# Decoder kernel: two batch slots hosted beside the last attention batch, two finished after it, and the residual bias adds spread over the Pool engine's steps

A Trainium2 kernel in raw Bass, reviewed for correctness before it was run.

## The reference

~~~python
import numpy as np
import jax
import jax.numpy as jnp
def _softmax(x, axis=-1):
    return jax.nn.softmax(x, axis=axis)
def _gelu(x):
    return jax.nn.gelu(x, approximate=True)
def _silu(x):
    return jax.nn.silu(x)
def _sigmoid(x):
    return jax.nn.sigmoid(x)
def _layernorm(x, axis=-1, eps=1e-05):
    m = jnp.mean(x, axis=axis, keepdims=True)
    v = jnp.var(x, axis=axis, keepdims=True)
    return (x - m) / jnp.sqrt(v + eps)
def _scatter_add(tgt, idx, src, axis=0):
    return tgt.at[idx].add(src)
def _segment_sum(src, seg, n):
    return jax.ops.segment_sum(src, seg, n)
kernel_name = 'mk_decoder_preln_d1_seqx_r8_1fac6d'
def setup_inputs(seed: int=0):
    np.random.seed(seed)
    _w = jnp.asarray
    def _rec_inputs():
        import jax
        import jax.numpy as jnp
        _rk = jax.random.key(seed)
        x = 0.0002417 + 0.9998 * jax.random.normal(jax.random.fold_in(_rk, 1), (4, 512, 128), jnp.float32)
        _lenS = 512 - jax.random.randint(jax.random.fold_in(_rk, 7), (4,), 0, max(1, 512 // 4) + 1, jnp.int32)
        _lenS2 = 77 - jax.random.randint(jax.random.fold_in(_rk, 8), (4,), 0, max(1, 77 // 4) + 1, jnp.int32)
        _ctx_1024P = jax.random.normal(jax.random.fold_in(_rk, 11), (4, 16, 128), jnp.float32)
        _ctx_1024c = jax.random.dirichlet(jax.random.fold_in(_rk, 511), 0.3 * jnp.ones((16,), jnp.float32), (4, 77))
        _ctx_1024t = jnp.einsum('bsk,bkd->bsd', _ctx_1024c, _ctx_1024P)
        _ctx_1024t = _ctx_1024t * jax.lax.rsqrt(jnp.mean(jnp.square(_ctx_1024t)) + 1e-12) * 0.953939
        ctx_1024 = 7.22013e-05 + 1.00017 * (_ctx_1024t + 0.3 * jax.random.normal(jax.random.fold_in(_rk, 611), (4, 77, 128), jnp.float32))
        return (x, ctx_1024)
    x, ctx_1024 = _rec_inputs()
    def _L0_attn_setup():
        import jax, jax.numpy as jnp
        import numpy as np
        B, N, D_IN, D_OUT, H = (2, 256, 128, 128, 16)
        HEAD_DIM = D_OUT // H
        key = jax.random.key(seed)
        ks = jax.random.split(key, 8)
        s = 0.02
        return {'x': jax.random.normal(ks[0], (B, N, D_IN), dtype=jnp.float32), 'Wq': jax.random.normal(ks[1], (D_IN, D_OUT), dtype=jnp.float32) * s, 'Wk': jax.random.normal(ks[2], (D_IN, D_OUT), dtype=jnp.float32) * s, 'Wv': jax.random.normal(ks[3], (D_IN, D_OUT), dtype=jnp.float32) * s, 'Wo': jax.random.normal(ks[4], (D_OUT, D_OUT), dtype=jnp.float32) * s, 'bo': jnp.zeros((D_OUT,), dtype=jnp.float32), 'w': jax.random.uniform(ks[5], (H,), dtype=jnp.float32), 'v': jax.random.uniform(ks[6], (H,), dtype=jnp.float32)}
    _L0_attn_all = _L0_attn_setup()
    _L0_attn_in = {k: v for k, v in _L0_attn_all.items() if k in ('Wq', 'Wk', 'Wv', 'Wo', 'bo', 'w', 'v')}
    del _L0_attn_all
    def _L0_xattn_setup():
        import jax, jax.numpy as jnp
        import numpy as np
        D_MODEL = 128
        B, S = (4, 256)
        key = jax.random.key(seed)
        ks = jax.random.split(key, 10)
        s = 1.0 / np.sqrt(D_MODEL)
        return {'k': jax.random.normal(ks[0], (B, S, D_MODEL), jnp.float32), 'v': jax.random.normal(ks[1], (B, S, D_MODEL), jnp.float32), 'q': jax.random.normal(ks[2], (B, S, D_MODEL), jnp.float32), 'Wk': jax.random.normal(ks[3], (D_MODEL, D_MODEL), jnp.float32) * s, 'Wv': jax.random.normal(ks[4], (D_MODEL, D_MODEL), jnp.float32) * s, 'bv': jnp.zeros((D_MODEL,), jnp.float32), 'Wq': jax.random.normal(ks[5], (D_MODEL, D_MODEL), jnp.float32) * s, 'bq': jnp.zeros((D_MODEL,), jnp.float32), 'Wo': jax.random.normal(ks[6], (D_MODEL, D_MODEL), jnp.float32) * s, 'bo': jnp.zeros((D_MODEL,), jnp.float32)}
    _L0_xattn_all = _L0_xattn_setup()
    _L0_xattn_in = {k: v for k, v in _L0_xattn_all.items() if k in ('Wk', 'Wv', 'bv', 'Wq', 'bq', 'Wo', 'bo')}
    del _L0_xattn_all
    def _L0_ffn_setup():
        import jax, jax.numpy as jnp
        import numpy as np
        MICRO_BATCHES = 2
        TOP_K = 2
        NUM_EXPERTS = 8
        B, S, D = (4, 512, 128)
        H = 4 * D
        key = jax.random.key(seed)
        ks = jax.random.split(key, 8)
        s = 0.02
        return {'x': jax.random.normal(ks[0], (B, S, D), jnp.float32), 'ln_scale': jnp.ones((D,), jnp.float32), 'ln_bias': jnp.zeros((D,), jnp.float32), 'attn_w': jax.random.normal(ks[1], (D, D), jnp.float32) * s, 'attn_b': jnp.zeros((D,), jnp.float32), 'gate_w': jax.random.normal(ks[2], (NUM_EXPERTS, D), jnp.float32) * s, 'w1': jax.random.normal(ks[3], (NUM_EXPERTS, D, H), jnp.float32) * s, 'b1': jnp.zeros((NUM_EXPERTS, H), jnp.float32), 'w2': jax.random.normal(ks[4], (NUM_EXPERTS, H, D), jnp.float32) * s, 'b2': jnp.zeros((NUM_EXPERTS, D), jnp.float32), 'next_w': jax.random.normal(ks[5], (D, D), jnp.float32) * s, 'next_b': jnp.zeros((D,), jnp.float32)}
    _L0_ffn_all = _L0_ffn_setup()
    _L0_ffn_in = {k: v for k, v in _L0_ffn_all.items() if k in ('ln_scale', 'ln_bias', 'attn_w', 'attn_b', 'gate_w', 'w1', 'b1', 'w2', 'b2', 'next_w', 'next_b')}
    del _L0_ffn_all
    return {'x': x, 'ctx_1024': ctx_1024, 'L0_attn_Wq': _L0_attn_in['Wq'], 'L0_attn_Wk': _L0_attn_in['Wk'], 'L0_attn_Wv': _L0_attn_in['Wv'], 'L0_attn_Wo': _L0_attn_in['Wo'], 'L0_attn_bo': _L0_attn_in['bo'], 'L0_attn_w': _L0_attn_in['w'], 'L0_attn_v': _L0_attn_in['v'], 'L0_xattn_Wk': _L0_xattn_in['Wk'], 'L0_xattn_Wv': _L0_xattn_in['Wv'], 'L0_xattn_bv': _L0_xattn_in['bv'], 'L0_xattn_Wq': _L0_xattn_in['Wq'], 'L0_xattn_bq': _L0_xattn_in['bq'], 'L0_xattn_Wo': _L0_xattn_in['Wo'], 'L0_xattn_bo': _L0_xattn_in['bo'], 'L0_ffn_ln_scale': _L0_ffn_in['ln_scale'], 'L0_ffn_ln_bias': _L0_ffn_in['ln_bias'], 'L0_ffn_attn_w': _L0_ffn_in['attn_w'], 'L0_ffn_attn_b': _L0_ffn_in['attn_b'], 'L0_ffn_gate_w': _L0_ffn_in['gate_w'], 'L0_ffn_w1': _L0_ffn_in['w1'], 'L0_ffn_b1': _L0_ffn_in['b1'], 'L0_ffn_w2': _L0_ffn_in['w2'], 'L0_ffn_b2': _L0_ffn_in['b2'], 'L0_ffn_next_w': _L0_ffn_in['next_w'], 'L0_ffn_next_b': _L0_ffn_in['next_b']}
def reference(x, ctx_1024, L0_attn_Wq, L0_attn_Wk, L0_attn_Wv, L0_attn_Wo, L0_attn_bo, L0_attn_w, L0_attn_v, L0_xattn_Wk, L0_xattn_Wv, L0_xattn_bv, L0_xattn_Wq, L0_xattn_bq, L0_xattn_Wo, L0_xattn_bo, L0_ffn_ln_scale, L0_ffn_ln_bias, L0_ffn_attn_w, L0_ffn_attn_b, L0_ffn_gate_w, L0_ffn_w1, L0_ffn_b1, L0_ffn_w2, L0_ffn_b2, L0_ffn_next_w, L0_ffn_next_b):
    import jax
    import jax.numpy as jnp
    def _L0_attn_ref(x, Wq, Wk, Wv, Wo, bo, w, v):
        import jax, jax.numpy as jnp
        import numpy as np
        B, N, D_IN, D_OUT, H = (2, 256, 128, 128, 16)
        HEAD_DIM = D_OUT // H
        b, n, _ = x.shape
        h = w.shape[0]
        hd = Wq.shape[1] // h
        def proj(W):
            return (x @ W).reshape(b, n, h, hd).transpose(0, 2, 1, 3)
        q, k, val = (proj(Wq), proj(Wk), proj(Wv))
        pos = jnp.arange(n)
        R = jnp.abs(pos[:, None] - pos[None, :]).astype(x.dtype)
        wv = w[:, None, None]
        vv = v[:, None, None]
        R_hat = (1.0 + jnp.exp(vv)) / (1.0 + jnp.exp(vv - wv * R))
        scores = jax.nn.relu(jnp.einsum('bhqd,bhkd->bhqk', q, k)) * R_hat[None]
        causal = jnp.triu(jnp.ones((n, n), dtype=bool), k=1)
        scores = jnp.where(causal[None, None], -jnp.inf, scores)
        attn = jax.nn.softmax(scores / np.sqrt(hd).astype(x.dtype), axis=-1)
        ctx = jnp.einsum('bhqk,bhkd->bhqd', attn, val)
        ctx = ctx.transpose(0, 2, 1, 3).reshape(b, n, h * hd)
        return ctx @ Wo + bo
    def _L0_xattn_ref(k, v, q, Wk, Wv, bv, Wq, bq, Wo, bo):
        import jax, jax.numpy as jnp
        import numpy as np
        D_MODEL = 128
        B, S = (4, 256)
        kp = jnp.einsum('bsd,ed->bse', k, Wk)
        vp = jnp.einsum('bsd,ed->bse', v, Wv) + bv
        qp = jnp.einsum('bsd,ed->bse', q, Wq) + bq
        scale = 1.0 / jnp.sqrt(jnp.float32(kp.shape[-1]))
        scores = jnp.einsum('bqd,bkd->bqk', qp, kp) * scale
        probs = jax.nn.softmax(scores, axis=-1)
        ctx = jnp.einsum('bqk,bkd->bqd', probs, vp)
        return jnp.einsum('bqd,ed->bqe', ctx, Wo) + bo
    def _L0_ffn_ref(x, ln_scale, ln_bias, attn_w, attn_b, gate_w, w1, b1, w2, b2, next_w, next_b):
        import jax, jax.numpy as jnp
        import numpy as np
        MICRO_BATCHES = 2
        TOP_K = 2
        NUM_EXPERTS = 8
        B, S, D = (4, 512, 128)
        H = 4 * D
        b, s, d = x.shape
        flat = x.reshape(b * s, d)
        mu = jnp.mean(flat, axis=-1, keepdims=True)
        var = jnp.mean((flat - mu) ** 2, axis=-1, keepdims=True)
        xn = (flat - mu) * jax.lax.rsqrt(var + 1e-05) * ln_scale + ln_bias
        x_attn = xn @ attn_w.T + attn_b + flat
        logits = x_attn @ gate_w.T
        _vals, _idx = jax.lax.top_k(logits, TOP_K)
        e = w1.shape[0]
        n = b * s // (MICRO_BATCHES * e)
        xe = x_attn.reshape(MICRO_BATCHES, e, n, d)
        h = jax.nn.gelu(jnp.einsum('mend,edh->menh', xe, w1) + b1[None, :, None, :], approximate=False)
        eo = jnp.einsum('menh,ehd->mend', h, w2) + b2[None, :, None, :]
        eo = eo.reshape(b * s, d)
        out = jax.nn.gelu(eo @ next_w.T + next_b, approximate=False)
        return out.reshape(b, s, d)
    x = x + _L0_attn_ref(_layernorm(x, axis=-1), L0_attn_Wq, L0_attn_Wk, L0_attn_Wv, L0_attn_Wo, L0_attn_bo, L0_attn_w, L0_attn_v)
    x = x + _L0_xattn_ref(ctx_1024, ctx_1024, _layernorm(x, axis=-1), L0_xattn_Wk, L0_xattn_Wv, L0_xattn_bv, L0_xattn_Wq, L0_xattn_bq, L0_xattn_Wo, L0_xattn_bo)
    x = x + _L0_ffn_ref(_layernorm(x, axis=-1), L0_ffn_ln_scale, L0_ffn_ln_bias, L0_ffn_attn_w, L0_ffn_attn_b, L0_ffn_gate_w, L0_ffn_w1, L0_ffn_b1, L0_ffn_w2, L0_ffn_b2, L0_ffn_next_w, L0_ffn_next_b)
    return x
_drawn_inputs = setup_inputs
def setup_inputs(seed=0):
    import zlib
    import numpy as np
    out = dict(_drawn_inputs(seed))
    spreads = {'L0_attn_bo': (0.0, 0.334),
     'L0_xattn_bv': (0.0, 0.284),
     'L0_xattn_bq': (0.0, 1.034),
     'L0_xattn_bo': (0.0, 0.393),
     'L0_ffn_ln_scale': (1.0, 0.6),
     'L0_ffn_ln_bias': (0.0, 0.8),
     'L0_ffn_attn_b': (0.0, 0.8),
     'L0_ffn_b1': (0.0, 0.8),
     'L0_ffn_b2': (0.0, 0.8),
     'L0_ffn_next_b': (0.0, 0.8)}
    factors = {'L0_attn_Wq': 8.0,
     'L0_attn_Wk': 8.0,
     'L0_attn_Wv': 8.0,
     'L0_attn_Wo': 8.0,
     'L0_attn_w': 8.0,
     'L0_attn_v': 8.0,
     'L0_ffn_attn_w': 8.0,
     'L0_ffn_w1': 8.0,
     'L0_ffn_w2': 8.0,
     'L0_ffn_next_w': 5.122}
    for name, (base, spread) in spreads.items():
        noise = np.random.default_rng([zlib.crc32(name.encode()), seed]).standard_normal(out[name].shape)
        drawn = base * np.exp(spread * noise) if base else spread * noise
        out[name] = jnp.asarray(drawn.astype(out[name].dtype))
    for name, factor in factors.items():
        out[name] = (out[name] * factor).astype(out[name].dtype)
    return out
~~~

## The kernel before

This version passed the check below.

Parts that the change does not touch are left out, as marked.

~~~python
from contextlib import ExitStack
import concourse.bass as bass
from concourse import mybir
ALU = mybir.AluOpType
ACT = mybir.ActivationFunctionType
AX = mybir.AxisListType
F32 = mybir.dt.float32
BF16 = mybir.dt.bfloat16
P = 128
LN_EPS = 1e-5
Q_PART = (0, 0, 0, 1, 1, 2)
K_PART = (0, 1, 2, 0, 1, 0)
SLOTS = len(Q_PART)
ROW_B1, ROW_B2, ROW_XBQ, ROW_LN_SCALE, ROW_LN_BIAS, ROW_ATTN_B, VEC_ROWS = 0, 32, 40, 41, 42, 43, 44
def decoder_kernel(nc, x, ctx_1024, L0_attn_Wq, L0_attn_Wk, L0_attn_Wv, L0_attn_Wo, L0_attn_bo, L0_attn_w,
                   L0_attn_v, L0_xattn_Wk, L0_xattn_Wv, L0_xattn_bv, L0_xattn_Wq, L0_xattn_bq, L0_xattn_Wo,
                   L0_xattn_bo, L0_ffn_ln_scale, L0_ffn_ln_bias, L0_ffn_attn_w, L0_ffn_attn_b, L0_ffn_w1,
                   L0_ffn_b1, L0_ffn_w2, L0_ffn_b2, L0_ffn_next_w, L0_ffn_next_b, out):
    B, N, D = x.shape
    H = L0_attn_w.shape[0]
    HD = D // H
    CL = ctx_1024.shape[1]
    E, _, FF = L0_ffn_w1.shape
    QT = N // P
    T = B * QT
    FC = FF // P
    HG = 4
    G = H // HG
    UNITS = G * QT
    STEPS = UNITS * HG
    VW = HD + 1
    MB = T // E
    STRIP = N + P
    PAIRS = E // QT
    BATCH_OF = [m * PAIRS + p for p in range(PAIRS) for m in range(MB)]
    ZS = 8
    SCORE_SCALE = 1.0 / float(HD) ** 0.5
    X_SCALE = 1.0 / float(D) ** 0.5
    FRONT = ("stats", "norm", "turn", "q", "k", "v", "parts")
    SIDE = ("vectors", "weights", "weights2", "context", "xkeys", "xvalues")
    STAGES = ("context", "context_turn", "attn_out", "xnorm", "xnorm_turn", "xquery", "xscore", "xprob_turn", "xcontext",
              "xout", "flat", "fnorm", "fnorm_turn", "xattn")
    SPARE = 7
    assert D == P and T % E == 0 and HG * 32 == P and PAIRS * MB == B and MB == 2
    with ExitStack() as ctx:
        def sb(name, shape, dt=F32):
            return ctx.enter_context(nc.sbuf_tensor(name, shape, dt))
        def sem(name):
            return ctx.enter_context(nc.semaphore(name))
        strip_dram = nc.dram_tensor("strip_scratch", [H, STRIP], F32, kind="Internal").ap()
        stack_dram = nc.dram_tensor("stack_scratch", [B, 2, H, HD, SLOTS, N], BF16, kind="Internal").ap()
        bank = ctx.enter_context(nc.psum_tensor("bank", [P, 8, 512], F32))
        ident = sb("ident", [P, P])
        res = sb("res", [P, T, D])
        norm = sb("norm", [P, T, D])
        flat = sb("flat", [P, T, D])
# ... lines 57 to 79 left out
        XWK, XWV, XWQ, XWO, FAW, FNW = range(6)
# ... lines 81 to 107 left out
        y_out = gate[:, 7:8, :].rearrange("p a (c n) -> p (a c) n", c=2)
        ld_x = [sem(f"ld_x{b}") for b in range(B)]
        ld_hw, ld_proj, ld_vec, ld_raw, ld_bc, ld_ctx, ld_wo, ld_ffn = (
            sem(n) for n in ("ld_hw", "ld_proj", "ld_vec", "ld_raw", "ld_bc", "ld_ctx", "ld_wo", "ld_ffn"))
        pool_step, dve_step, act_step = sem("pool_step"), sem("dve_step"), sem("act_step")
        ident_ready, dist_ready, e_ready, strip_ready = (
            sem(n) for n in ("ident_ready", "dist_ready", "e_ready", "strip_ready"))
        negw_ready = sem("negw_ready")
        strip_written = sem("strip_written")
        gate_loaded = [sem(f"gate_loaded{g}") for g in range(G)]
        ln_stats, ln_rstd, ln_done = ([sem(f"{n}{k}") for k in range(4)] for n in ("ln_stats", "ln_rstd", "ln_done"))
        xnT_psum, xnT_ready = sem("xnT_psum"), sem("xnT_ready")
        qk_psum, qk_hi, qk_res, qk_mid, qk_lo = (
            sem(n) for n in ("qk_psum", "qk_hi", "qk_res", "qk_mid", "qk_lo"))
        v_psum, v_ready = sem("v_psum"), sem("v_ready")
        side_psum, side_ready = sem("side_psum"), sem("side_ready")
        biased = sem("biased")
        stack_written = sem("stack_written")
        stack_loaded = [sem(f"stack_loaded{g}") for g in range(G)]
        v_copied, o_zero = sem("v_copied"), sem("o_zero")
        AHEAD = 5
        score_ready, rectified, gated, shifted_even, shifted_odd, turned, exped, masked, pv_done, o_copied, o_turned, ctx_saved = (
            sem(n) for n in ("score_ready", "rectified", "gated", "shifted_even", "shifted_odd", "turned", "exped", "masked", "pv_done",
                             "o_copied", "o_turned", "ctx_saved"))
        d_psum = {name: sem(f"psum_{name}") for name in STAGES}
        d_out = {name: sem(f"out_{name}") for name in STAGES}
        dve_passed, pool_passed = sem("dve_passed"), sem("pool_passed")
        xmax_ready = sem("xmax_ready")
        up_psum, hid_ready, down_psum, eo_ready, next_psum, pre_ready, act_ready, y_ready = (
            sem(n) for n in ("up_psum", "hid_ready", "down_psum", "eo_ready", "next_psum", "pre_ready",
                             "act_ready", "y_ready"))
        y_stored = [sem("y_stored0"), sem("y_stored1")]
        x_v = x.rearrange("b (q p) d -> b p q d", p=P)
        out_v = out.rearrange("b (q p) d -> q p b d", p=P)
        res_v = res[:, :, :].rearrange("p (b q) d -> p b q d", q=QT)
        def steps():
            for s in range(STEPS):
                u = s // HG
                yield s, u, u // QT, u % QT, (u // QT) * HG + s % HG
        def wait_batch(eng, signal, b, per_batch, k):
            if isinstance(b, int) and b * per_batch + k <= 0:
                return
            eng.wait_ge(signal, b * per_batch + k)
        def hold(eng, passed):
            eng.sem_inc(passed, 1)
        ACT_DELAY, DVE_DELAY, POOL_DELAY = -2, 2, 1
        def front_bank(name, b):
            return SPARE if b else {"turn": 3, "q": 4, "k": 5, "v": SPARE}[name]
        def stage_banks(b):
            return (bank[:, SPARE, :], bank[:, SPARE, :]) if b < B - 1 else (bank[:, 0, :], bank[:, 1, :])
        def spread(items, first, every):
            return [(first + int(i * every), item) for i, item in enumerate(items)]
        BESIDE = {
            0: spread([(name, b) for b in range(1, B) for name in FRONT] + [(name, None) for name in SIDE]
                      + [("bias", b) for b in range(B)], 1, 1.9),
            B - 1: spread([(name, b) for name in STAGES for b in range(B - 1)], 4, 1.38),
        }
        def beside(b, s, delay):
            if isinstance(b, int):
                for at, item in BESIDE.get(b, []):
                    if min(max(at + delay, 0), STEPS - 1) == s:
                        yield item
        def after_attention():
            tick = 0
            for i, name in enumerate(STAGES):
                yield "stage", name
                if i % 3 == 2 and tick < QT:
                    yield "tick", tick
                    tick += 1
# ... lines 177 to 181 left out
        def _(sp):
            sp.dma_start(res[:, 0:QT, :], x_v[BATCH_OF[0]]).then_inc(ld_x[0], 16)
            sp.dma_start(hw[:, 0:1], L0_attn_w.rearrange("(h o) -> h o", o=1)).then_inc(ld_hw, 16)
            sp.dma_start(hw[:, 1:2], L0_attn_v.rearrange("(h o) -> h o", o=1)).then_inc(ld_hw, 16)
            for dst, src in ((wq, L0_attn_Wq), (wk, L0_attn_Wk), (wv, L0_attn_Wv)):
                sp.dma_start(dst[:, :], src).then_inc(ld_proj, 16)
            for b in range(1, B):
                sp.dma_start(res[:, b * QT:(b + 1) * QT, :], x_v[BATCH_OF[b]]).then_inc(ld_x[b], 16)
            def write_stack(b):
                sp.wait_ge(qk_lo, b * 2 + 2)
# ... lines 192 to 230 left out
            for dst, src in ((bo_b, L0_attn_bo), (bv_b, L0_xattn_bv), (xbo_b, L0_xattn_bo),
                             (nb_b, L0_ffn_next_b)):
                sp.dma_start(dst[:, :], bass.AP(tensor=src.tensor, offset=0, ap=[[0, P], [1, D]])
                             ).then_inc(ld_bc, 16)
            sp.dma_start(wo[:, :], L0_attn_Wo).then_inc(ld_wo, 16)
            with sp.Fori(1, B) as b:
                write_stack(b)
                for g in range(G):
                    sp.wait_ge(score_ready, b * STEPS - STEPS + (g + 1) * QT * HG)
                    read_stack(b, g)
            sp.dma_start(w1[:, :, :], L0_ffn_w1.rearrange("e d f -> d e f")).then_inc(ld_ffn, 16)
# ... lines 242 to 249 left out
        def _(pool):
            pool.memset(ident[:, :], 0.0).then_inc(pool_step, 1)
            pool.memset(mhalf[:, :], -0.5)
            pool.iota(dist, pattern=[[1, N]], base=0, channel_multiplier=0,
                      allow_small_or_imprecise_dtypes=True).then_inc(dist_ready, 1)
            pool.wait_ge(pool_step, 1)
            pool.affine_select(out=ident[:, :], in_=ident[:, :], compare_op=ALU.not_equal, fill=1.0, base=0,
                               pattern=[[-1, P]], channel_multiplier=1).then_inc(ident_ready, 1)
            steps_done = [1]
            def layer_norm_rstd(k, b):
                ts = slice(b * QT, (b + 1) * QT)
                pool.wait_ge(ln_stats[k], b + 1)
                pool.tensor_scalar(rstd[:, ts], mv[:, ts, 1], LN_EPS, 1.0, ALU.add, ALU.mult
                                   ).then_inc(pool_step, 1)
                steps_done[0] += 1
                pool.wait_ge(pool_step, steps_done[0])
                pool.tensor_tensor(rstd[:, ts], rstd[:, ts], mhalf[:, :], ALU.pow).then_inc(ln_rstd[k], 1)
            def low_part(i):
                b, qk = i // 2, i % 2
                pool.wait_ge(qk_mid, i + 1)
                pool.tensor_tensor(parts[:, b, qk, 2, :], residue[:, i % 2, :], parts[:, b, qk, 1, :],
                                   ALU.subtract).then_inc(qk_lo, 1)
            def front(name, b):
                if name == "stats":
                    layer_norm_rstd(0, b)
                elif name == "v":
                    low_part(2 * b)
                elif name == "parts":
                    low_part(2 * b + 1)
                elif name == "bias":
                    if b == 0:
                        pool.wait_ge(ld_bc, 64)
                    pool.wait_ge(ln_done[0], b + 1)
                    for t in range(b * QT, (b + 1) * QT):
                        pool.tensor_tensor(res[:, t, :], res[:, t, :], bo_b[:, :], ALU.add).then_inc(biased, 1)
            def stage(name, b):
                if name == "attn_out":
                    layer_norm_rstd(1, b)
                elif name == "xnorm_turn":
                    pool.wait_ge(ln_done[1], b + 1)
                    for t in range(b * QT, (b + 1) * QT):
                        pool.tensor_tensor(res[:, t, :], res[:, t, :], xbo_b[:, :], ALU.add).then_inc(biased, 1)
                elif name == "xout":
                    layer_norm_rstd(2, b)
                elif name == "flat":
                    layer_norm_rstd(3, b)
            for name in FRONT:
                front(name, 0)
            def mask(b, u):
                if isinstance(b, int) and b * UNITS + u < 0:
                    return
                qt = u % QT
                wait_batch(pool, exped, b, STEPS, HG * (u + 1))
                hold(pool, pool_passed)
                diag = probT[:, (u % 2) * HG:(u % 2) * HG + HG, qt * P:(qt + 1) * P]
                pool.affine_select(out=diag, in_=diag, compare_op=ALU.is_ge, fill=0.0, base=0,
                                   pattern=[[0, HG], [1, P]], channel_multiplier=-1).then_inc(masked, 1)
            def batch(b):
                for s, u, g, qt, h in steps():
                    n = (qt + 1) * P
                    if s % (QT * HG) == 0:
                        pool.wait_ge(v_ready, b + 1)
                        wait_batch(pool, pv_done, b, UNITS, (g + 1) * QT - UNITS)
                        hs = slice(g * HG, (g + 1) * HG)
                        pool.tensor_copy(v_cur[:, :, hs, :].rearrange("p k h w -> p k (h w)"),
                                         v_all[:, b, :, hs, :].rearrange("p k h w -> p k (h w)")
                                         ).then_inc(v_copied, 1)
                    if s % 2 == 1:
                        pool.wait_ge(gated, b * STEPS + s + 1)
                        hold(pool, pool_passed)
                        pool.tensor_scalar(zbuf[:, s % ZS, 0:n], zbuf[:, s % ZS, 0:n], -1.0,
                                           rowmax[:, s % ZS:s % ZS + 1], ALU.mult, ALU.add
                                           ).then_inc(shifted_odd, 1)
                    if s % HG == 1:
                        mask(b, u - 1)
                    for name, slot in beside(b, s, POOL_DELAY):
                        (front if b == 0 else stage)(name, slot)
            batch(0)
            with pool.Fori(1, B - 1) as b:
                batch(b)
            batch(B - 1)
            mask(B, -1)
            for what, which in after_attention():
                if what == "stage":
                    stage(which, B - 1)
        @block.scalar
        def _(act):
            def o_copy(b, u):
                if isinstance(b, int) and b * UNITS + u < 0:
                    return
                wait_batch(act, pv_done, b, UNITS, u + 1)
                wait_batch(act, o_turned, b, UNITS, u - 1)
                nc.scalar.copy(o_sb[:, u % 2, :], bank[:, 6, 0:P]).then_inc(o_copied, 1)
            def ctx_save(b, u):
                if isinstance(b, int) and b * UNITS + u < 0:
                    return
                tile = b * QT + u % QT if u >= 0 else b * QT - QT + u % QT
                g = u % UNITS // QT
                wait_batch(act, o_turned, b, UNITS, u + 1)
# ... lines 349 to 354 left out
            act.wait_ge(dist_ready, 1)
            nc.scalar.activation(dist, dist, ACT.Exp, bias=hw[:, 1:2], scale=hw[:, 2:3]
                                 ).then_inc(e_ready, 1)
            def high(i):
# ... lines 359 to 364 left out
            def front(name, b):
# ... lines 366 to 375 left out
                elif name in SIDE[:5]:
# ... lines 377 to 381 left out
                    act.wait_ge(side_psum, n + 1)
                    nc.scalar.copy(dst, bank[:, SPARE, 0:cols]).then_inc(side_ready, 1)
            def stage(name, b):
                low, high = stage_banks(b)
                if name in ("context_turn", "xnorm_turn", "xcontext"):
                    act.wait_ge(d_psum[name], b + 1)
                    nc.scalar.copy(featA[:, b, :], low).then_inc(d_out[name], 1)
                elif name == "xquery":
                    act.wait_ge(d_psum[name], b + 1)
                    nc.scalar.activation(featB[:, b, :], high, ACT.Identity,
                                         bias=vecT[:, ROW_XBQ:ROW_XBQ + 1]).then_inc(d_out[name], 1)
                elif name == "xscore":
                    act.wait_ge(xmax_ready, b + 1)
# ... lines 395 to 405 left out
                elif name == "xattn":
                    act.wait_ge(d_psum[name], b + 1)
                    nc.scalar.activation(xat[:, b, :], high, ACT.Identity,
                                         bias=vecT[:, ROW_ATTN_B:ROW_ATTN_B + 1]).then_inc(d_out[name], 1)
            for name in FRONT:
                front(name, 0)
            def rectify(b, s):
                n = (s // HG % QT + 1) * P
                act.wait_ge(score_ready, b * STEPS + s + 1)
                nc.scalar.activation(bank[:, s % 4, 0:n], bank[:, s % 4, 0:n], ACT.Relu).then_inc(rectified, 1)
            def batch(b, last_batch):
                for s, u, g, qt, h in steps():
                    n = (qt + 1) * P
                    if s % 2 == 0:
                        if s + AHEAD < STEPS:
                            rectify(b, s + AHEAD)
                        elif not last_batch:
                            rectify(b + 1, s + AHEAD - STEPS)
                    act.wait_ge(turned, b * STEPS + s + 1)
                    if s % HG == 0:
                        wait_batch(act, pv_done, b, UNITS, u - 1)
                    nc.scalar.activation(probT[:, (u % 2) * HG + s % HG, 0:n], bank[:, 4 + s % 2, 0:n],
                                         ACT.Exp, scale=-1.0 if s % 2 else 1.0).then_inc(exped, 1)
                    if s % HG == 2:
                        o_copy(b, u - 1)
                    if s % HG == 0:
                        ctx_save(b, u - 2)
                    for name, slot in beside(b, s, ACT_DELAY):
                        (front if b == 0 else stage)(name, slot)
            for s in range(1, AHEAD, 2):
                rectify(0, s)
# ... lines 437 to 443 left out
            def tick(i):
                if i < E:
                    if i >= 2:
                        act.wait_ge(down_psum, i - 1)
                    for c in range(FC):
                        act.wait_ge(up_psum, i * FC + c // 2 * 2 + 2)
                        nc.scalar.activation(hid[:, (i % 2) * FC + c, :],
                                             bank[:, 4 + c // 2, (c % 2) * MB * P:(c % 2 + 1) * MB * P], ACT.Gelu,
                                             bias=vecT[:, ROW_B1 + i * FC + c:ROW_B1 + i * FC + c + 1]
                                             ).then_inc(hid_ready, 1)
                if 2 <= i < E + 2:
                    act.wait_ge(pre_ready, i - 1)
                    if i >= 4:
                        act.wait_ge(y_ready, i - 3)
                    nc.scalar.activation(act_out[:, i % 2, :], pre[:, i % 2, :], ACT.Gelu).then_inc(act_ready, 1)
            for what, which in after_attention():
                if what == "stage":
                    stage(which, B - 1)
                else:
                    tick(which)
        @block.vector
        def _(dve):
            chain = [0]
            def link(ins):
                chain[0] += 1
                ins.then_inc(dve_step, 1)
                dve.wait_ge(dve_step, chain[0])
            def layer_norm_stats(k, b):
                for q in range(QT):
                    last = dve.bn_stats(stats[:, q, :], res[:, b * QT + q, :] if k < 3 else flat[:, b * QT + q, :])
                link(last)
                for q in range(QT):
# ... lines 476 to 478 left out
            def layer_norm_apply(k, b):
                src, dst = (res, norm) if k < 2 else (res, flat) if k == 2 else (flat, norm)
                dve.wait_ge(ln_rstd[k], b + 1)
                for q in range(QT):
                    t = b * QT + q
                    last = dve.tensor_scalar(dst[:, t, :], src[:, t, :], mv[:, t, 0:1], rstd[:, t:t + 1],
                                             ALU.subtract, ALU.mult)
                last.then_inc(ln_done[k], 1)
            dve.memset(strip[:, 0:P - 1], 0.0)
            dve.memset(strip[:, STRIP - 1:STRIP], 0.0)
# ... lines 489 to 500 left out
            def front(name, b):
# ... lines 502 to 518 left out
                elif name == "xvalues":
                    dve.wait_ge(side_psum, 6)
                    dve.wait_ge(ld_bc, 64)
                    dve.tensor_tensor(vp[:, :, :], bank[0:CL, SPARE, :].rearrange("p (b d) -> p b d", d=D),
                                      bv_b[0:CL, :].rearrange("p (o d) -> p o d", o=1).to_broadcast([CL, B, D]),
                                      ALU.add).then_inc(side_ready, 1)
            def stage(name, b):
                ts = slice(b * QT, (b + 1) * QT)
                low, high = stage_banks(b)
                if name == "context":
                    dve.wait_ge(ctx_saved, (b + 1) * UNITS)
                    link(dve.reciprocal(ctx_rec[:, ts, :], ctx_sum[:, ts, :, HD]))
                    dve.tensor_tensor(norm[:, ts, :].rearrange("p t (h w) -> p (t h) w", w=HD),
                                      ctx_sum[:, ts, :, 0:HD].rearrange("p t h w -> p (t h) w"),
                                      ctx_rec[:, ts, :].rearrange("p t (h o) -> p (t h) o", o=1
                                                                  ).to_broadcast([P, QT * H, HD]),
                                      ALU.mult).then_inc(d_out[name], 1)
                elif name == "attn_out":
                    dve.wait_ge(d_psum[name], b + 1)
                    dve.wait_ge(biased, T)
                    link(dve.tensor_tensor(res[:, ts, :], high.rearrange("p (t d) -> p t d", d=D),
                                           res[:, ts, :], ALU.add))
                    layer_norm_stats(1, b)
                elif name == "xnorm":
                    layer_norm_apply(1, b)
                elif name == "xscore":
                    dve.wait_ge(d_psum[name], b + 1)
                    link(dve.tensor_reduce(xmax[:, ts], low.rearrange("p (t k) -> p t k", k=P)[:, :, 0:CL],
                                           AX.X, ALU.max))
                    dve.tensor_scalar(xmax[:, ts], xmax[:, ts], -X_SCALE, None, ALU.mult
                                      ).then_inc(xmax_ready, 1)
                elif name == "xprob_turn":
                    dve.wait_ge(d_psum[name], b + 1)
                    dve.tensor_copy(xprobT[:, b, :], high[0:CL, :]).then_inc(d_out[name], 1)
                elif name == "xout":
                    dve.wait_ge(d_out["xscore"], b + 1)
                    link(dve.reciprocal(xrec[:, ts], xsum[:, ts]))
                    dve.wait_ge(biased, T + (b + 1) * QT)
                    dve.wait_ge(d_psum[name], b + 1)
                    for q in range(QT):
                        t = b * QT + q
                        last = dve.scalar_tensor_tensor(out=res[:, t, :], in0=high[:, q * P:(q + 1) * P],
                                                        scalar=xrec[:, t:t + 1], in1=res[:, t, :],
                                                        op0=ALU.mult, op1=ALU.add)
                    link(last)
                    layer_norm_stats(2, b)
                elif name == "flat":
                    layer_norm_apply(2, b)
                    dve.wait_ge(ln_done[2], b + 1)
                    layer_norm_stats(3, b)
                elif name == "fnorm":
# ... lines 570 to 572 left out
            def shift(b, s):
                n = (s // HG % QT + 1) * P
                wait_batch(dve, gated, b, STEPS, s + 1)
                dve.tensor_scalar(zbuf[:, s % ZS, 0:n], zbuf[:, s % ZS, 0:n], 0.0, rowmax[:, s % ZS:s % ZS + 1],
                                  ALU.max, ALU.subtract).then_inc(shifted_even, 1)
            def batch(b):
                for s, u, g, qt, h in steps():
                    n = (qt + 1) * P
                    if isinstance(b, int) and b == 0 and s % (QT * HG) == 0:
                        dve.wait_ge(gate_loaded[g], 16)
                    wait_batch(dve, turned, b, STEPS, s - ZS + 1)
                    if s % 2 == 1:
                        dve.wait_ge(rectified, b * (STEPS // 2) + s // 2 + 1)
                    else:
                        dve.wait_ge(score_ready, b * STEPS + s + 1)
                    hold(dve, dve_passed)
                    dve.tensor_tensor_reduce(zbuf[:, s % ZS, 0:n], bank[:, s % 4, 0:n],
                                             gate[:, h, 0:n][:, ::-1], 1.0, 0.0, ALU.mult, ALU.max,
# ... lines 591 to 593 left out
                    for name, slot in beside(b, s, DVE_DELAY):
                        (front if b == 0 else stage)(name, slot)
            batch(0)
            with dve.Fori(1, B - 1) as b:
                batch(b)
            batch(B - 1)
            def tick(i):
                if 2 <= i < E + 2:
# ... lines 602 to 605 left out
                    dve.tensor_tensor(pre[:, f % 2, :].rearrange("p (m d) -> p m d", d=D),
                                      bank[:, 7, 0:MB * D].rearrange("p (m d) -> p m d", d=D),
                                      nb_b[:, :].rearrange("p (o d) -> p o d", o=1).to_broadcast([P, MB, D]),
                                      ALU.add).then_inc(pre_ready, 1)
                if i >= 3:
                    f = i - 3
# ... lines 612 to 614 left out
                    dve.tensor_tensor(y_out[:, f % 2, :].rearrange("p (m d) -> p m d", d=D),
                                      act_out[:, f % 2, :].rearrange("p (m d) -> p m d", d=D),
                                      res_v[:, f // QT * MB:(f // QT + 1) * MB, f % QT, :], ALU.add
                                      ).then_inc(y_ready, 1)
                if 1 <= i < E + 1:
                    f = i - 1
                    dve.wait_ge(down_psum, f + 1)
                    if f >= 2:
                        dve.wait_ge(next_psum, f - 1)
                    dve.tensor_scalar(eo[:, f % 2, :], bank[:, 6, 0:MB * P],
                                      vecT[:, ROW_B2 + f:ROW_B2 + f + 1], None, ALU.add).then_inc(eo_ready, 1)
            for what, which in after_attention():
                if what == "stage":
                    stage(which, B - 1)
                else:
                    tick(which)
        @block.tensor
        def _(pe):
            mm, turn = nc.tensor.matmul, nc.tensor.transpose
            pe.wait_ge(ident_ready, 1)
            pe.wait_ge(ld_proj, 48)
            def front(name, b):
                if name == "turn":
                    pe.wait_ge(ln_done[0], b + 1)
                    if b:
                        pe.wait_ge(v_ready, b)
# ... lines 641 to 644 left out
                elif name in ("q", "k"):
                    pe.wait_ge(xnT_ready, b + 1)
                    if b and name == "k":
                        pe.wait_ge(qk_res, 2 * b + 1)
                    mm(bank[:, front_bank(name, b), :], (wq if name == "q" else wk)[:, :], featA[:, b, :],
                       start=True, stop=True).then_inc(qk_psum, 1)
                elif name == "v":
# ... lines 652 to 657 left out
                elif name in SIDE:
                    n = SIDE.index(name)
                    if n:
                        pe.wait_ge(side_ready, n)
                    if name == "vectors":
                        pe.wait_ge(v_ready, B)
                        pe.wait_ge(ld_vec, 96)
                        last = turn(bank[:, SPARE, 0:VEC_ROWS], vecs[:, :], ident[0:VEC_ROWS, 0:VEC_ROWS])
                    elif name == "weights":
                        pe.wait_ge(ld_raw, 96)
                        for i in range(4):
                            last = turn(bank[:, SPARE, i * P:(i + 1) * P], raw_w[:, i, :], ident[:, :])
                    elif name == "weights2":
                        for i in range(2):
                            last = turn(bank[:, SPARE, i * P:(i + 1) * P], raw_w[:, 4 + i, :], ident[:, :])
                    elif name == "context":
                        pe.wait_ge(ld_ctx, 16 * B)
                        for i in range(B):
                            last = turn(bank[:, SPARE, i * CL:(i + 1) * CL], ctx_in[:, i, :], ident[0:CL, 0:CL])
                    elif name == "xkeys":
                        last = mm(bank[:, SPARE, 0:B * CL], wT[:, XWK, :],
                                  ctxT[:, :, :].rearrange("p b s -> p (b s)"), start=True, stop=True)
                    elif name == "xvalues":
                        for i in range(B):
                            last = mm(bank[0:CL, SPARE, i * P:(i + 1) * P], ctxT[:, i, :], wT[:, XWV, :],
                                      start=True, stop=True)
                    last.then_inc(side_psum, 1)
            read_out = dict(d_out, attn_out=ln_stats[1], xout=ln_stats[2])
            bank_user = [None]
            def stage(name, b):
                if name in ("context", "xnorm", "flat", "fnorm"):
                    return
                low, high = stage_banks(b)
                tiles = [(slice(q * P, (q + 1) * P), b * QT + q) for q in range(QT)]
                if b < B - 1:
                    if bank_user[0]:
                        pe.wait_ge(read_out[bank_user[0][0]], bank_user[0][1] + 1)
                    bank_user[0] = (name, b)
                if name in ("context_turn", "xnorm_turn", "fnorm_turn"):
                    pe.wait_ge({"context_turn": d_out["context"], "xnorm_turn": ln_done[1],
                                "fnorm_turn": ln_done[3]}[name], b + 1)
                    for cols, t in tiles:
                        last = turn(low[:, cols], norm[:, t, :], ident[:, :])
                elif name == "attn_out":
                    if b == 0:
                        pe.wait_ge(ld_wo, 16)
                    pe.wait_ge(d_out["context_turn"], b + 1)
                    for cols, t in tiles:
                        last = mm(high[:, cols], featA[:, b, cols], wo[:, :], start=True, stop=True)
                elif name == "xquery":
                    pe.wait_ge(d_out["xnorm_turn"], b + 1)
                    last = mm(high, wT[:, XWQ, :], featA[:, b, :], start=True, stop=True)
                elif name == "xscore":
# ... lines 711 to 736 left out
            LAG = 2
            def scores(b, s):
                _, u, g, qt, h = plan[s]
                n, i, j = (qt + 1) * P, h % 2, h // 2
                if s % (QT * HG) == 0:
                    pe.wait_ge(stack_loaded[g], b * 64 + 64)
                wait_batch(pe, gated, b, STEPS, s - 3)
                r = slice(64 * i, 64 * i + SLOTS * HD)
                mm(bank[:, s % 4, 0:n], qk_stack[r, 0, j, qt * P:(qt + 1) * P], qk_stack[r, 1, j, 0:n],
                   start=True, stop=True).then_inc(score_ready, 1)
            def turn_step(b, s):
                if isinstance(b, int) and b * STEPS + s < 0:
                    return
                qt = s // HG % QT
                wait_batch(pe, shifted_odd if s % 2 else shifted_even, b, STEPS // 2, s // 2 + 1)
                wait_batch(pe, exped, b, STEPS, s - 1)
                for k in range(qt + 1):
                    last = turn(bank[:, 4 + s % 2, k * P:(k + 1) * P], zbuf[:, s % ZS, k * P:(k + 1) * P],
# ... lines 755 to 800 left out
            def tick(i):
                if i < E:
# ... lines 803 to 806 left out
                    for c in range(FC):
                        if i >= 1 and c % 2 == 0:
                            pe.wait_ge(hid_ready, (i - 1) * FC + c + 2)
                        mm(bank[:, 4 + c // 2, (c % 2) * MB * P:(c % 2 + 1) * MB * P], w1[:, i, c * P:(c + 1) * P],
# ... lines 811 to 820 left out
                    last.then_inc(next_psum, 1)
                if 1 <= i < E + 1:
                    f = i - 1
                    if f >= 1:
                        pe.wait_ge(eo_ready, f)
                    for c in range(FC):
                        pe.wait_ge(hid_ready, f * FC + c + 1)
                        last = mm(bank[:, 6, 0:MB * P], w2[:, f, c, :], hid[:, (f % 2) * FC + c, :],
                                  start=(c == 0), stop=(c == FC - 1))
                    last.then_inc(down_psum, 1)
            for what, which in after_attention():
                if what == "stage":
                    stage(which, B - 1)
                else:
                    tick(which)
_INS = ['x', 'ctx_1024', 'L0_attn_Wq', 'L0_attn_Wk', 'L0_attn_Wv', 'L0_attn_Wo', 'L0_attn_bo', 'L0_attn_w',
        'L0_attn_v', 'L0_xattn_Wk', 'L0_xattn_Wv', 'L0_xattn_bv', 'L0_xattn_Wq', 'L0_xattn_bq', 'L0_xattn_Wo',
        'L0_xattn_bo', 'L0_ffn_ln_scale', 'L0_ffn_ln_bias', 'L0_ffn_attn_w', 'L0_ffn_attn_b', 'L0_ffn_w1',
        'L0_ffn_b1', 'L0_ffn_w2', 'L0_ffn_b2', 'L0_ffn_next_w', 'L0_ffn_next_b']
def kernel(**inputs):
    import numpy as _np
    import concourse.bacc as _bacc
    from concourse import mybir as _mybir
    from concourse.bass_utils import run_bass_kernel_spmd as _run
    nc = _bacc.Bacc("TRN2", target_bir_lowering=False, num_devices=1)
    arrays, args = {}, []
    for name in _INS:
        a = _np.ascontiguousarray(inputs[name])
        arrays[f"in_{name}"] = a
        args.append(nc.dram_tensor(f"in_{name}", a.shape, _mybir.dt.from_np(a.dtype), kind="ExternalInput").ap())
    shape = tuple(inputs["x"].shape)
    args.append(nc.dram_tensor("out_x", shape, _mybir.dt.float32, kind="ExternalOutput").ap())
    decoder_kernel(nc, *args)
    r = _run(nc, [arrays], core_ids=[0])
    return r.results[0]["out_x"]
~~~

## The change

The later stages of only two batch slots (`HOSTED = 2`) now run beside the last attention batch. The other two slots run as an interleaved pair after attention, each with its own two PSUM banks, so that one slot's latency hides behind the other's work. The Pool engine's bias work is cut into single-tile adds: the attention bias goes at fixed steps of every batch, and the cross-attention bias goes over four consecutive stages. The cross-attention adds get a semaphore of their own, `xbiased`.

~~~diff
--- before.py
+++ after.py
@@ -39,8 +39,11 @@
     FRONT = ("stats", "norm", "turn", "q", "k", "v", "parts")
     SIDE = ("vectors", "weights", "weights2", "context", "xkeys", "xvalues")
     STAGES = ("context", "context_turn", "attn_out", "xnorm", "xnorm_turn", "xquery", "xscore", "xprob_turn", "xcontext",
               "xout", "flat", "fnorm", "fnorm_turn", "xattn")
+    XBIAS = STAGES[4:4 + QT]
+    BIAS_AT = 14
+    HOSTED = 2
     SPARE = 7
     assert D == P and T % E == 0 and HG * 32 == P and PAIRS * MB == B and MB == 2
     with ExitStack() as ctx:
         def sb(name, shape, dt=F32):
@@ -120,9 +123,9 @@
         qk_psum, qk_hi, qk_res, qk_mid, qk_lo = (
             sem(n) for n in ("qk_psum", "qk_hi", "qk_res", "qk_mid", "qk_lo"))
         v_psum, v_ready = sem("v_psum"), sem("v_ready")
         side_psum, side_ready = sem("side_psum"), sem("side_ready")
-        biased = sem("biased")
+        biased, xbiased = sem("biased"), sem("xbiased")
         stack_written = sem("stack_written")
         stack_loaded = [sem(f"stack_loaded{g}") for g in range(G)]
         v_copied, o_zero = sem("v_copied"), sem("o_zero")
         AHEAD = 5
@@ -153,15 +156,15 @@
         ACT_DELAY, DVE_DELAY, POOL_DELAY = -2, 2, 1
         def front_bank(name, b):
             return SPARE if b else {"turn": 3, "q": 4, "k": 5, "v": SPARE}[name]
         def stage_banks(b):
-            return (bank[:, SPARE, :], bank[:, SPARE, :]) if b < B - 1 else (bank[:, 0, :], bank[:, 1, :])
+            return (bank[:, SPARE, :], bank[:, SPARE, :]) if b < HOSTED else (bank[:, b % 2, :], bank[:, 2 + b % 2, :])
         def spread(items, first, every):
             return [(first + int(i * every), item) for i, item in enumerate(items)]
         BESIDE = {
             0: spread([(name, b) for b in range(1, B) for name in FRONT] + [(name, None) for name in SIDE]
-                      + [("bias", b) for b in range(B)], 1, 1.9),
-            B - 1: spread([(name, b) for name in STAGES for b in range(B - 1)], 4, 1.38),
+, 1, 1.9),
+            B - 1: spread([(name, b) for name in STAGES for b in range(HOSTED)], 2, 2),
         }
         def beside(b, s, delay):
             if isinstance(b, int):
                 for at, item in BESIDE.get(b, []):
@@ -275,21 +278,15 @@
                 elif name == "v":
                     low_part(2 * b)
                 elif name == "parts":
                     low_part(2 * b + 1)
-                elif name == "bias":
-                    if b == 0:
-                        pool.wait_ge(ld_bc, 64)
-                    pool.wait_ge(ln_done[0], b + 1)
-                    for t in range(b * QT, (b + 1) * QT):
-                        pool.tensor_tensor(res[:, t, :], res[:, t, :], bo_b[:, :], ALU.add).then_inc(biased, 1)
             def stage(name, b):
                 if name == "attn_out":
                     layer_norm_rstd(1, b)
-                elif name == "xnorm_turn":
+                elif name in XBIAS:
+                    t = b * QT + XBIAS.index(name)
                     pool.wait_ge(ln_done[1], b + 1)
-                    for t in range(b * QT, (b + 1) * QT):
-                        pool.tensor_tensor(res[:, t, :], res[:, t, :], xbo_b[:, :], ALU.add).then_inc(biased, 1)
+                    pool.tensor_tensor(res[:, t, :], res[:, t, :], xbo_b[:, :], ALU.add).then_inc(xbiased, 1)
                 elif name == "xout":
                     layer_norm_rstd(2, b)
                 elif name == "flat":
                     layer_norm_rstd(3, b)
@@ -321,8 +318,15 @@
                                            rowmax[:, s % ZS:s % ZS + 1], ALU.mult, ALU.add
                                            ).then_inc(shifted_odd, 1)
                     if s % HG == 1:
                         mask(b, u - 1)
+                    if s % (STEPS // QT) == BIAS_AT:
+                        if isinstance(b, int) and b == 0 and s == BIAS_AT:
+                            pool.wait_ge(ld_bc, 64)
+                        t = b * QT + s // (STEPS // QT)
+                        pool.wait_ge(ln_done[0], b + 1)
+                        hold(pool, pool_passed)
+                        pool.tensor_tensor(res[:, t, :], res[:, t, :], bo_b[:, :], ALU.add).then_inc(biased, 1)
                     for name, slot in beside(b, s, POOL_DELAY):
                         (front if b == 0 else stage)(name, slot)
             batch(0)
             with pool.Fori(1, B - 1) as b:
@@ -330,9 +334,10 @@
             batch(B - 1)
             mask(B, -1)
             for what, which in after_attention():
                 if what == "stage":
-                    stage(which, B - 1)
+                    for b in range(HOSTED, B):
+                        stage(which, b)
         @block.scalar
         def _(act):
             def o_copy(b, u):
                 if isinstance(b, int) and b * UNITS + u < 0:
@@ -457,9 +462,10 @@
                         act.wait_ge(y_ready, i - 3)
                     nc.scalar.activation(act_out[:, i % 2, :], pre[:, i % 2, :], ACT.Gelu).then_inc(act_ready, 1)
             for what, which in after_attention():
                 if what == "stage":
-                    stage(which, B - 1)
+                    for b in range(HOSTED, B):
+                        stage(which, b)
                 else:
                     tick(which)
         @block.vector
         def _(dve):
@@ -534,9 +540,9 @@
                                                                   ).to_broadcast([P, QT * H, HD]),
                                       ALU.mult).then_inc(d_out[name], 1)
                 elif name == "attn_out":
                     dve.wait_ge(d_psum[name], b + 1)
-                    dve.wait_ge(biased, T)
+                    dve.wait_ge(biased, (b + 1) * QT)
                     link(dve.tensor_tensor(res[:, ts, :], high.rearrange("p (t d) -> p t d", d=D),
                                            res[:, ts, :], ALU.add))
                     layer_norm_stats(1, b)
                 elif name == "xnorm":
@@ -552,9 +558,9 @@
                     dve.tensor_copy(xprobT[:, b, :], high[0:CL, :]).then_inc(d_out[name], 1)
                 elif name == "xout":
                     dve.wait_ge(d_out["xscore"], b + 1)
                     link(dve.reciprocal(xrec[:, ts], xsum[:, ts]))
-                    dve.wait_ge(biased, T + (b + 1) * QT)
+                    dve.wait_ge(xbiased, (b + 1) * QT)
                     dve.wait_ge(d_psum[name], b + 1)
                     for q in range(QT):
                         t = b * QT + q
                         last = dve.scalar_tensor_tensor(out=res[:, t, :], in0=high[:, q * P:(q + 1) * P],
@@ -624,9 +630,10 @@
                     dve.tensor_scalar(eo[:, f % 2, :], bank[:, 6, 0:MB * P],
                                       vecT[:, ROW_B2 + f:ROW_B2 + f + 1], None, ALU.add).then_inc(eo_ready, 1)
             for what, which in after_attention():
                 if what == "stage":
-                    stage(which, B - 1)
+                    for b in range(HOSTED, B):
+                        stage(which, b)
                 else:
                     tick(which)
         @block.tensor
         def _(pe):
@@ -688,9 +695,9 @@
                 if name in ("context", "xnorm", "flat", "fnorm"):
                     return
                 low, high = stage_banks(b)
                 tiles = [(slice(q * P, (q + 1) * P), b * QT + q) for q in range(QT)]
-                if b < B - 1:
+                if b < HOSTED:
                     if bank_user[0]:
                         pe.wait_ge(read_out[bank_user[0][0]], bank_user[0][1] + 1)
                     bank_user[0] = (name, b)
                 if name in ("context_turn", "xnorm_turn", "fnorm_turn"):
@@ -829,9 +836,10 @@
                                   start=(c == 0), stop=(c == FC - 1))
                     last.then_inc(down_psum, 1)
             for what, which in after_attention():
                 if what == "stage":
-                    stage(which, B - 1)
+                    for b in range(HOSTED, B):
+                        stage(which, b)
                 else:
                     tick(which)
 _INS = ['x', 'ctx_1024', 'L0_attn_Wq', 'L0_attn_Wk', 'L0_attn_Wv', 'L0_attn_Wo', 'L0_attn_bo', 'L0_attn_w',
         'L0_attn_v', 'L0_xattn_Wk', 'L0_xattn_Wv', 'L0_xattn_bv', 'L0_xattn_Wq', 'L0_xattn_bq', 'L0_xattn_Wo',
~~~

## The check

The check is the build for the chip, then a run in the instruction-level simulator with its race detector on. The run must end, and the outputs must be finite and agree with the reference within bounds. The ways it can end:

A. it passes
B. a data race: two accesses to the same memory (SBUF, PSUM or DRAM) that nothing orders, a PSUM bank conflict among them
C. a semaphore race: a wait that different increments can meet, or an increment or clear that is not ordered with a wait and can change what the wait sees
D. deadlock or hang: instructions wait on each other for ever, whether the build finds the cycle, the simulator stops, or the run times out
E. NaN or inf turns up in an output or on the way
F. wrong values: finite, but they differ from the reference by more than the check allows
G. a read of memory that was never written or still holds another tile's data, or an access out of bounds
H. the build refuses the kernel: no space, an operand or instruction that the hardware rules do not allow, or a check of the builder such as low-precision accumulation
I. the chip stops the program with an error

## The review, before the run

Sizes: B=4, QT=4, T=16, STEPS=64, E=8. `XBIAS` is xnorm_turn, xquery, xscore, xprob_turn.

**PSUM banks after attention.** Slot 2 gets banks 0 and 2, slot 3 gets banks 1 and 3. PE's `context_turn` for slot 2 waits for `d_out["context"]` at 3. DVE reaches that increment only after its whole last batch, so its score reads are finished. ACT's Relu touches only the odd banks, and DVE waited for it. Slot 3 also needs `ctx_saved` at 64. The visible tick code uses banks 4 to 7. Reuse of low and high within a slot follows the old slot-3 chain. Safe.

**Hosted slots in bank 7.** `bank_user` now covers `b < HOSTED` and still serialises bank 7. The 28 items sit at steps 2 to 56, so no delay clips at step 63. ACT waits at s-2 for DVE work at s+2, as before, and `AHEAD = 5` has already rectified the odd steps that DVE needs. No new cycle is visible.

**Ticks 0 to 3.** `BATCH_OF` is [0,2,1,3], so experts 0 to 3 need only slots 0 and 1, which are hosted. PE's exact wait for `xattn` is in a left-out line. A wait for three slots there would hang, but the slot pairing suggests two.

**Attention bias.** Steps 14, 30, 46 and 62 of each batch add one tile each. `biased` therefore rises in tile order, and `(b + 1) * QT` covers every tile of slots up to b. The adds follow `ln_done[0]`, and `ld_bc` is awaited once at batch 0, step 14. Visible SP code issues those loads before its later score waits. Safe.

**Cross-attention bias: the place that deserves the least trust.** Previously one stage added all four tiles of a slot, so increments came slot by slot. Now each stage adds one tile, and the slot is the inner loop. After attention Pool runs `for b in range(HOSTED, B): stage(which, b)`. Starting from 8, `xbiased` counts:
- 9: tile 8 (slot 2); 10: tile 12 (slot 3)
- 11: tile 9; 12: tile 13
- 13: tile 10; 14: tile 14
- 15: tile 11; 16: tile 15

DVE's `xout` for slot 2 waits `dve.wait_ge(xbiased, (b + 1) * QT)`, which is 12. That proves tiles 8, 9, 12 and 13. The loop then reads and rewrites `res[:, t, :]` for t = 8 to 11. Pool's in-place adds to tiles 10 and 11 are increments 13 and 15, which the wait does not cover.

Another ordering path is missing. The other DVE waits there on other engines are `d_out["xscore"]` from ACT and `d_psum["xout"]` from PE, and neither depends on those Pool adds. Pool's next signal to DVE is `ln_rstd[2]`, which itself waits for the statistics taken after `xout`. The two engines' read-modify-writes of tiles 10 and 11 are unordered.

Slot 0 has the same miscount: `xbiased` at 4 proves tiles 0, 1, 4 and 5. There, Pool's later `shifted_odd` increments feed PE turns before `xout`, which may order tiles 2 and 3 by accident. Slots 1 and 3 wait for 8 and 16, which are full counts.

In time, Pool probably finishes well before DVE reaches `xout`, so the values may well be right. A detector that follows semaphore order should still report the pair.

**Semaphores.** `xbiased` has one producer, so no different engines' increments can meet its waits. `pool_step` still counts only unrolled calls.

**Shapes, build, numerics.** `t` is a loop-index expression of the kind `ctx_save` already uses. The stray leading comma in `BESIDE` is valid inside the call. No new dtype or tensor appears, and the arithmetic is the same sum in the same order.

Chances: A 11%, B 78%, C 2%, D 5%, E 0.5%, F 1.5%, G 1%, H 0.5%, I 0.5%.

Forecast: B

## The result

The version failed with a data race.

~~~text
RaceCondition: Single-core race (core 0)
READ(res) without proper synchronization with prior op WRITE(res) which is Pool instruction #278, but this READ is only synchronized with Pool instructions through #277.
Prior Instruction I-1026 :  PL TensorTensor wait:S[ln_done1]>=3 out=[dt.float32@res_set+1280:[[2048, 128], [1, 128]]] in=[dt.float32@res_set+1280:[[2048, 128], [1, 128]], dt.float32@xbo_b_set:[[128, 128], [1, 128]]] op=AluOpType.add  update:S[xbiased]++1
Current Instruction I-3908 : DVE TensorScalarPtr out=[dt.float32@res_set+1280:[[2048, 128], [1, 128]]] in=[dt.float32@bank_set+1280:[[4096, 128], [1, 128]], dt.float32@xrec_set+10:[[16, 128], [1, 1]], dt.float32@res_set+1280:[[2048, 128], [1, 128]]] op0=AluOpType.mult reverse0=False op1=AluOpType.add reverse1=False apply_transpose=False is_tensor_scalar_addr=False is_scalar_tensor_tensor=True is_tensor_tensor_scan=False negate_second_output=False 
~~~

## The repair

A later version passed the same check. Against the failing version:

~~~diff
--- before.py
+++ after.py
@@ -118,19 +118,20 @@
         negw_ready = sem("negw_ready")
         strip_written = sem("strip_written")
         gate_loaded = [sem(f"gate_loaded{g}") for g in range(G)]
         ln_stats, ln_rstd, ln_done = ([sem(f"{n}{k}") for k in range(4)] for n in ("ln_stats", "ln_rstd", "ln_done"))
         xnT_psum, xnT_ready = sem("xnT_psum"), sem("xnT_ready")
         qk_psum, qk_hi, qk_res, qk_mid, qk_lo = (
             sem(n) for n in ("qk_psum", "qk_hi", "qk_res", "qk_mid", "qk_lo"))
         v_psum, v_ready = sem("v_psum"), sem("v_ready")
         side_psum, side_ready = sem("side_psum"), sem("side_ready")
-        biased, xbiased = sem("biased"), sem("xbiased")
+        biased = sem("biased")
+        xbiased = [sem(f"xbiased{b}") for b in range(B)]
         stack_written = sem("stack_written")
         stack_loaded = [sem(f"stack_loaded{g}") for g in range(G)]
         v_copied, o_zero = sem("v_copied"), sem("o_zero")
         AHEAD = 5
         score_ready, rectified, gated, shifted_even, shifted_odd, turned, exped, masked, pv_done, o_copied, o_turned, ctx_saved = (
             sem(n) for n in ("score_ready", "rectified", "gated", "shifted_even", "shifted_odd", "turned", "exped", "masked", "pv_done",
                              "o_copied", "o_turned", "ctx_saved"))
         d_psum = {name: sem(f"psum_{name}") for name in STAGES}
         d_out = {name: sem(f"out_{name}") for name in STAGES}
@@ -279,19 +280,19 @@
                     low_part(2 * b)
                 elif name == "parts":
                     low_part(2 * b + 1)
             def stage(name, b):
                 if name == "attn_out":
                     layer_norm_rstd(1, b)
                 elif name in XBIAS:
                     t = b * QT + XBIAS.index(name)
                     pool.wait_ge(ln_done[1], b + 1)
-                    pool.tensor_tensor(res[:, t, :], res[:, t, :], xbo_b[:, :], ALU.add).then_inc(xbiased, 1)
+                    pool.tensor_tensor(res[:, t, :], res[:, t, :], xbo_b[:, :], ALU.add).then_inc(xbiased[b], 1)
                 elif name == "xout":
                     layer_norm_rstd(2, b)
                 elif name == "flat":
                     layer_norm_rstd(3, b)
             for name in FRONT:
                 front(name, 0)
             def mask(b, u):
                 if isinstance(b, int) and b * UNITS + u < 0:
                     return
@@ -553,19 +554,19 @@
                                            AX.X, ALU.max))
                     dve.tensor_scalar(xmax[:, ts], xmax[:, ts], -X_SCALE, None, ALU.mult
                                       ).then_inc(xmax_ready, 1)
                 elif name == "xprob_turn":
                     dve.wait_ge(d_psum[name], b + 1)
                     dve.tensor_copy(xprobT[:, b, :], high[0:CL, :]).then_inc(d_out[name], 1)
                 elif name == "xout":
                     dve.wait_ge(d_out["xscore"], b + 1)
                     link(dve.reciprocal(xrec[:, ts], xsum[:, ts]))
-                    dve.wait_ge(xbiased, (b + 1) * QT)
+                    dve.wait_ge(xbiased[b], QT)
                     dve.wait_ge(d_psum[name], b + 1)
                     for q in range(QT):
                         t = b * QT + q
                         last = dve.scalar_tensor_tensor(out=res[:, t, :], in0=high[:, q * P:(q + 1) * P],
                                                         scalar=xrec[:, t:t + 1], in1=res[:, t, :],
                                                         op0=ALU.mult, op1=ALU.add)
                     link(last)
                     layer_norm_stats(2, b)
                 elif name == "flat":
~~~

## Why

**Which access.** A row of `res` holds 2048 elements, which is 16 tiles of 128. Element offset 1280 is therefore tile 10, the third tile of slot 2. The reader agrees on this. `xrec_set+10` is column 10, and `bank_set+1280` is bank 2, column 256, which is slot 2's `high` at q = 2. The writer waits `S[ln_done1]>=3`, which is `pool.wait_ge(ln_done[1], b + 1)` with b = 2. So the pair is Pool's cross-attention bias add on tile 10 and DVE's `xout` read of the same tile.

**The count.** Three lines combine:
- `t = b * QT + XBIAS.index(name)` adds one tile per stage.
- After attention, Pool runs `for b in range(HOSTED, B): stage(which, b)`, so the slot is the inner loop.
- DVE still waits `dve.wait_ge(xbiased, (b + 1) * QT)`, a threshold that holds for every slot only if all four adds of one slot come before any add of the next.

Slots 0 and 1 bring `xbiased` to 8 during the last batch. The next increments are tile 8 (9), tile 12 (10), tile 9 (11), tile 13 (12), tile 10 (13), tile 14 (14), tile 11 (15) and tile 15 (16). Slot 2 waits for 12, which proves tiles 8, 9, 12 and 13.

DVE's loop then reads tiles 8 and 9, which are covered, and tile 10, which is not. That matches the message. Nothing but waits stands between the adds for tiles 13 and 10 in Pool's code, so #277 fits the add that brings the count to 12, and #278 is the add on tile 10. "only synchronized with Pool instructions through #277" also rules out any other ordering path, including one through left-out lines. Tile 11 has the same gap, but the report stops at the first pair.

The version before was sound because one stage added all four tiles of a slot. Its count therefore rose slot by slot.

**The repair.** `xbiased = [sem(f"xbiased{b}") for b in range(B)]` gives each slot its own counter. `.then_inc(xbiased[b], 1)` raises only that one, and `dve.wait_ge(xbiased[b], QT)` asks for 4 of it. Only tiles 4b to 4b+3 raise counter b, so 4 means all four adds of that slot are done, however the slots interleave. This cures the fault, because the missing order now exists. The repaired version passed the same check. The split of `biased` from the list of semaphores is part of the same edit, and no line of the diff is unrelated.

Raising slot 2's threshold to 15 would also cover its tiles, but it depends on the interleave (not run).

**Not settled.** Slot 0 had the same miscount: a wait for 4 proves tiles 0, 1, 4 and 5. DVE passes slot 0's `xout` inside its last batch, before slot 2's, and no report came from there. Some other chain, probably through `shifted_odd` and PE, most likely ordered tiles 2 and 3. Some of the PE lines that would show it are left out. The run also does not show whether the add to tile 10 had finished by the time DVE read it.

## On a chip

It could do harm: the Trainium skill's "Trainium Architecture — The Big Picture" says that engines are ordered only by semaphores and that unsynchronised access to the same memory is a real hazard, so DVE could read tile 10 or 11 without its bias, or one of the two in-place updates could be lost. By the code, nothing holds Pool back once `ln_done[1]` reaches 4, while DVE must still wait for several PE and ACT stages, so the values would probably be right in most runs. No chip run is shown.

## The review in hindsight

The review found the fault and its letter. The deciding step was to write out `xbiased` increment by increment with its tile ("11: tile 9; 12: tile 13") and set the list against the wait of 12, rather than accept `(b + 1) * QT` as four increments per slot. It then checked the other waits in `xout` for a second path and found none, which the message's "through #277" bears out. It named tiles 10 and 11, and the tool reported tile 10.

It also kept the two bias counters apart. `biased` passed because its tiles rise in order, although its threshold has the same form.

On slot 0 it said that later `shifted_odd` increments "may order tiles 2 and 3 by accident". The absence of a report there fits, but that chain rests on left-out PE lines and could not be closed by reading. No real flaw shows in the argument that decided the forecast.

## What to carry to other kernels

Where each write raises a shared counter itself and no other path orders it, a wait on that counter proves a write done only if that write's increment falls within the threshold in every order in which the increments can arrive. When a change splits one group of increments into pieces, or swaps the order of loops around them, list each increment with the item it stands for and check every threshold against that list. Where several groups can interleave, a counter per group with a wait for that group's own total does not depend on the order. Values that would come out right by timing do not make such a pair ordered.
